# A change to a kernel

A Trainium2 kernel in raw Bass for eight cores. Each change is traced through the code before it is run; then its result is given, and at the end why.

## The inputs

From the reference program:

~~~python
kernel_name = 'mk_recurrent_d1_jaxref_2048_cb9241'
def setup_inputs(seed: int = 0):
    np.random.seed(seed)
    _w = jnp.asarray
    def _L0_attn_setup():
        import jax, jax.numpy as jnp
        import numpy as np
        B, L, DM, H, N = (4, 4096, 2048, 32, 128)
        HD = DM // H
        key = jax.random.key(seed)
        ks = jax.random.split(key, 6)
        x = jax.random.normal(ks[0], (B, L, DM), dtype=jnp.float32)
        Wx = jax.random.normal(ks[1], (DM, 2 * N + H), dtype=jnp.float32) * 0.02
        Wg = jax.random.normal(ks[2], (DM, DM), dtype=jnp.float32) * 0.02
        bg = jnp.zeros((DM,), dtype=jnp.float32)
        Wo = jax.random.normal(ks[3], (DM, DM), dtype=jnp.float32) * 0.02
        A = -1.0 + 0.1 * jax.random.normal(ks[4], (H, N), dtype=jnp.float32)
        Dp = jnp.ones((H,), dtype=jnp.float32)
        return {'x': x, 'Wx': Wx, 'Wg': Wg, 'bg': bg, 'Wo': Wo, 'A': A, 'Dp': Dp}
    _L0_attn_in = _L0_attn_setup()
    def _L0_ffn_setup():
        import jax, jax.numpy as jnp
        import numpy as np
        DIM = 2048
        INNER = 8192
        EPS_RMS = 1e-06
        EPS_Q = 1e-05
        def simple_rms_norm(x, dim):
            rms = jnp.sqrt(jnp.mean(x * x, axis=-1, keepdims=True) + EPS_RMS)
            return x / rms * dim ** (-0.5)
        def activation_quant(x):
            scale = 127.0 / jnp.clip(jnp.max(jnp.abs(x), axis=-1, keepdims=True), EPS_Q)
            return jnp.clip(jnp.round(x * scale), -128, 127) / scale
        def weight_quant(w):
            return jnp.sign(w) * jnp.mean(jnp.abs(w))
        def bit_linear(x, w, b, dim_in):
            x_norm = simple_rms_norm(x, dim_in)
            x_q = activation_quant(x_norm)
            w_q = weight_quant(w)
            return jnp.einsum('bsd,od->bso', x_q, w_q) + b
        key = jax.random.key(seed)
        k1, k2, k3, k4, k5 = jax.random.split(key, 5)
        bound1 = 1.0 / np.sqrt(DIM)
        bound2 = 1.0 / np.sqrt(INNER)
        return {'x': jax.random.normal(k1, (4, 2048, DIM), dtype=jnp.float32), 'w1': jax.random.uniform(k2, (INNER, DIM), jnp.float32, -bound1, bound1), 'b1': jax.random.uniform(k3, (INNER,), jnp.float32, -bound1, bound1), 'w2': jax.random.uniform(k4, (DIM, INNER), jnp.float32, -bound2, bound2), 'b2': jax.random.uniform(k5, (DIM,), jnp.float32, -bound2, bound2)}
    _L0_ffn_in = _L0_ffn_setup()
    _d = {
        "L0_attn_x": _L0_attn_in["x"],
        "L0_attn_Wx": _L0_attn_in["Wx"],
        "L0_attn_Wg": _L0_attn_in["Wg"],
        "L0_attn_bg": _L0_attn_in["bg"],
        "L0_attn_Wo": _L0_attn_in["Wo"],
        "L0_attn_A": _L0_attn_in["A"],
        "L0_attn_Dp": _L0_attn_in["Dp"],
        "L0_ffn_w1": _L0_ffn_in["w1"],
        "L0_ffn_b1": _L0_ffn_in["b1"],
        "L0_ffn_w2": _L0_ffn_in["w2"],
        "L0_ffn_b2": _L0_ffn_in["b2"],
    }
    _x0 = _d["L0_attn_x"]
    _d["L0_attn_x"] = jax.random.normal(jax.random.fold_in(jax.random.key(seed), 1), (4, 2048, 2048), dtype=_x0.dtype)
    del _x0
    return _d
~~~

## The kernel

This version passes the check below. Parts that the changes do not touch are left out, as marked.

~~~python
import numpy as np
import ml_dtypes
from contextlib import ExitStack
import concourse.bass as bass
import concourse.mybir as mybir
from concourse.bass_utils import run_bass_kernel_spmd
F32 = mybir.dt.float32
BF16 = mybir.dt.bfloat16
I32 = mybir.dt.int32
AF = mybir.ActivationFunctionType
ALU = mybir.AluOpType
AX = mybir.AxisListType
B_, T, D = 4, 2048, 2048
H, N, HD = 32, 128, 64
INNER = 8192
TOWN = 1024
NCORES = 8
SQD = float(np.sqrt(D))
MAGIC = 12582912.0
def build_program():
    nc = bass.Bass("TRN2", target_bir_lowering=False)
    def dram(name, shape, dt, kind="ExternalInput"):
        return nc.dram_tensor(name, shape, dt, kind=kind).ap()
    x_hbm = dram("x_sh", [T, D], F32)
    maskc_hbm = dram("maskc", [64, 1], F32)
    Wx_hbm = dram("Wx", [128, 16 * 320], F32)
    Wg_hbm = dram("Wg", [16, 128, 2048], F32)
    bgc_hbm = dram("bgc", [128, 16], F32)
    Wo_hbm = dram("Wo", [D, D], F32)
    At_hbm = dram("At", [N, H], F32)
    Dpc_hbm = dram("Dpc", [128, 16], F32)
    w1_hbm = dram("w1blk", [64, 128, 2048], F32)
    b1B_hbm = dram("b1B", [128, INNER], F32)
    w2_hbm = dram("w2blk", [64, 128, 2048], F32)
    b2B_hbm = dram("b2B", [128, D], F32)
    onehot_hbm = dram("onehot", [128, 95], F32)
    sel_hbm = dram("selst", [64, 16 * 128], BF16)
    bsel_hbm = dram("bsel", [64, H * 128], BF16)
    eyeb_hbm = dram("eyeb", [128, 128], BF16)
    out_hbm = dram("out", [TOWN, D], F32, "ExternalOutput")
    S1_hbm = dram("S1sc", [8, 16, 128, 512], F32, "Internal")
    S2_hbm = dram("S2sc", [24, 128, 512], F32, "Internal")
    s_hbm = dram("ssc", [32, 128, 512], F32, "Internal")
    al2_hbm = dram("al2sc", [1, 128], F32, "Internal")
    EARLY = [[(0, 0)], [(0, 1)], [(0, 2), (1, 0), (1, 1)], [(1, 2), (0, 3), (1, 3)],
             [(0, 4), (1, 4), (2, 0), (2, 1)], [(0, 5), (1, 5), (2, 2), (2, 3)],
             [(2, 4), (2, 5), (0, 6), (1, 6)], [(2, 6), (0, 7), (1, 7), (2, 7)]]
    NE = sum(len(tile) for tile in EARLY)
    GROUPS = [g for tile in EARLY for g in tile] + [(ib, t) for ib in range(3, 16) for t in range(8)]
    BLOCK_END = [max(n for n, g in enumerate(GROUPS) if g[0] == ib) + 1 for ib in range(16)]
    EVICT_MID = {2: (0,), 4: (4,), 5: (6,), 6: (10,), 7: (12,)}
    EVICT_END = {3: (2,), 5: (8,), 7: (14,)}
    EVICT_LAST = (16, 18, 20, 22)
    def early_groups(L):
        first = sum(len(g) for g in EARLY[:L])
        return range(first, first + len(EARLY[L]))
    def sign_of(n):
        return 4 * (n // 8 + 1) + (n % 8) // 2 if n % 2 == 0 and n // 8 < 15 else None
    def resum_of(n):
        return (n - 65) // 4 if n >= 65 and n % 4 == 1 else None
    def own_turn(n):
        return n - 32 if 32 <= n < 40 else None
    def other_factors_of(n):
        if n in (32, 36):
            return 8 + (n - 32) // 4
        return 10 + (n - 44) // 2 if 44 <= n < 56 and n % 2 == 0 else None
    def other_turn(n):
        return 8 + (n - 41) // 2 if 41 <= n < 56 and n % 2 else None
    def turn_of(n):
        return own_turn(n) if own_turn(n) is not None else other_turn(n)
    def proj_step(n):
        return n - 56 if 56 <= n < 60 else None
    U0 = 61
    def unit_of(n):
        return n - U0 if U0 <= n < U0 + 64 else None
    def weigh_of(n):
        return (n - U0 - 4) // 2 if n >= U0 + 4 and (n - U0) % 2 == 0 else None
    def ysum_of(n):
        return (n - U0 - 6) // 2 if n >= U0 + 6 and (n - U0) % 2 == 0 else None
    ROW_DVE = [0] + [2 * c for c in range(1, 16)]
    ROW_ACT = [0, 1, 3, 6, 8, 8, 10, 14, 18, 20, 22, 24, 24, 28, 32, 36]
    TURN_MID = {7: (0, 0), 8: (0, 2), 14: (1, 1), 15: (1, 3)}
    TURN_END = {7: (0, 1), 8: (0, 3), 13: (1, 0), 14: (1, 2)}
    def wo_ahead(t):
        return {2: range(0, 5), 3: range(7, 14), 4: range(16, 23), 5: range(25, 32)}.get(t, range(0))
    def wo_between(t, j):
        return {(2, 0): 5, (2, 2): 6, (3, 0): 14, (3, 2): 15, (4, 0): 23, (4, 2): 24}.get((t, j))
    WO_GELU = {(3, 1): (5, 6), (3, 3): (7, 8), (4, 1): (14, 15), (4, 3): (16, 17), (5, 1): (23, 24), (5, 3): (25, 26)}
    WO_SQUARE = {2: (0, 1), 3: (9, 10), 4: (18, 19), 5: (27, 28, 29, 30, 31)}
    WO_TURN = {(2, 3): (2, 3), (2, 7): (4,), (3, 1): (11,), (3, 3): (12,), (3, 7): (13,), (4, 1): (20,), (4, 3): (21,),
               (4, 7): (22,)}
    ORDER1 = [(q, True, False) for q in range(16)]
    for n in range(NE, 128):
        if sign_of(n) is not None:
            ORDER1.append((sign_of(n), True, True))
        if resum_of(n) is not None:
            ORDER1.append((resum_of(n), False, False))
    SIGNS1 = [sum(sg for _, sg, _ in ORDER1[:i + 1]) for i in range(len(ORDER1))]
    SUMS1 = [sum(sm for _, _, sm in ORDER1[:i + 1]) for i in range(len(ORDER1))]
    RESUMS1 = [sum(not sg for _, sg, _ in ORDER1[:i + 1]) for i in range(len(ORDER1))]
    PLACE1 = {q: i for i, (q, sg, _) in enumerate(ORDER1) if sg}
    REPLACE1 = {q: i for i, (q, sg, _) in enumerate(ORDER1) if not sg}
    ORDER2 = []
    for q in range(64):
        ORDER2.append((q, True, q < 48))
        if 16 <= q < 48 and q % 2:
            ORDER2.append((48 + (q - 16) // 2, False, True))
    SIGNS2 = [sum(s for _, s, _ in ORDER2[:i + 1]) for i in range(len(ORDER2))]
    SUMS2 = [sum(a for _, _, a in ORDER2[:i + 1]) for i in range(len(ORDER2))]
    PLACE2 = {q: i for i, (q, sign, _) in enumerate(ORDER2) if sign}
    LAST_SUM = max(i for i in range(len(ORDER2)) if ORDER2[i][2])
    def sums_upto(q):
        return [i for i in range(PLACE2[q] + 1) if ORDER2[i][2]]
    def f2_tile_end(db, t):
        return 8 * (16 * db + 15) + t + 1 if db < 3 else 8 * 60 + 4 * (t + 1)
    with ExitStack() as ctx:
        base = nc.sbuf_base
        base = (base + 31) // 32 * 32
        def sb(name, at, cols, dt):
            return nc.alloc_sbuf_tensor_at(name, [128, cols], dt, offset=base + at)
        KB = 1024
        ls = sb("ls", 0, 48, F32)
        magic = sb("magic", 192, 1, F32)
        qsm = sb("qsm", 256, 128, F32)
        eyeb = sb("eyeb_t", 768, 128, BF16)
        At = sb("At_t", 1024, 32, F32)
        Dpc = sb("Dpc_t", 1152, 16, F32)
        bgc = sb("bgc_t", 1216, 16, F32)
        onehot = sb("onehot_t", 1280, 95, F32)
        a1col = sb("a1col", 1664, 24, F32)
        alphas = sb("alphas", 1760, 4, F32)
        aw1 = sb("aw1", 206 * KB, 128, F32)
        onesf = sb("onesf", 206 * KB + 512, 128, F32)
        hs = sb("hs", 207 * KB + 512, 24, F32)
        maskc = sb("maskc_t", 207 * KB + 608, 1, F32)
        pexp = sb("pexp", 207 * KB + 640, 2, F32)
        bnb = sb("bnb", 207 * KB + 672, 24, F32)
        etmp = sb("etmp", 4 * KB, 512, F32)
        sl = [sb("sl0", 6 * KB, 16 * 512, BF16), sb("sl1", 118 * KB, 16 * 512, BF16),
              sb("sl2", 70 * KB, 16 * 512, BF16), sb("sl3", 86 * KB, 16 * 512, BF16)]
# ... lines 141 to 163 left out
        yfB = sb("yfB", 158 * KB, 16 * TOWN, BF16)
        b1B = sb("b1B_t", 6 * KB, INNER, F32)
        row = sb("row", 102 * KB, INNER, F32)
        k2c = [sb(f"k2c{i}", (134 + 2 * i) * KB, 1024, BF16) for i in range(4)]
        sqd = sb("sqd", 134 * KB, 2048, BF16)
        sev = [sb("sev0", 140 * KB, 512, F32), sb("sev1", 2 * KB, 512, F32), sb("sev2", 4 * KB, 512, F32)]
        WoB = [sb(f"WoB{i}", at * KB, 16 * 256, BF16) for i, at in enumerate((142, 150, 190, 198))]
        k2T = [sb(f"k2T{t}", at * KB, INNER, BF16) for t, at in enumerate((38, 54, 70, 86, 142, 158, 174, 190))]
# ... lines 172 to 181 left out
        pm = ctx.enter_context(nc.psum_tensor("pm", [128, 4096], F32))
        pmb = pm.bitcast(BF16)
        def S(name):
            return ctx.enter_context(nc.semaphore(name))
# ... lines 186 to 195 left out
        w1_in = [S(f"w1_in{i}") for i in range(3)]
        sgn1, abs1, f1_done = S("sgn1"), S("abs1"), S("f1_done")
        ev1_dve, ev1_act = S("ev1_dve"), S("ev1_act")
        s1_out = [S(f"s1_out{i}") for i in range(4)]
# ... lines 200 to 207 left out
        pg_done, pyb_done, gt_done, sf_done, yf_done = S("pg_done"), S("pyb_done"), S("gt_done"), S("sf_done"), S("yf_done")
        row_in = [S(f"row_in{i}") for i in range(4)]
        z_done, ge_done, sq2_done, mx_done = S("z_done"), S("ge_done"), S("sq2_done"), S("mx_done")
        hst, pw2_done = S("row_stat"), S("pw2_done")
        q1_done, q2_done, tp_done, tev_done = S("q1_done"), S("q2_done"), S("tp_done"), S("tev_done")
        wo_in = [S(f"wo_in{i}") for i in range(2)]
        wo_done, sev_done = S("wo_done"), S("sev_done")
        s_out = [S(f"s_out{i}") for i in range(3)]
        w2_in, w2p_in = [S(f"w2_in{i}") for i in range(3)], [S(f"w2p_in{i}") for i in range(3)]
        sgn2, abs2, f2_done = S("sgn2"), S("abs2"), S("f2_done")
# ... lines 218 to 228 left out
        def bank(b):
            return pm[:, b * 512:(b + 1) * 512]
        def bank_bf(b):
            return pmb[:, b * 1024:(b + 1) * 1024]
        def w2_ready(i):
            first = PLACE2[48]
            if i < first:
                return w2_in[i % 3], 16 * (i // 3 + 1)
            return w2p_in[i % 3], 16 * ((i - first) // 3 + 1)
        def s_place(v):
            return sin[v % 4] if v < 24 else sin8[v - 24]
        def x_place(v):
            return xin[v % 4] if v < 24 else xin8[v - 24] if v < 28 else xin[v - 28]
        def s_ready(v):
            return (s_in[v % 4], 16 * (v // 4 + 1)) if v < 24 else (s8_in[v - 24], 16)
        def x_ready(v):
            return (xf_in[v % 4], 16 * (v // 4 + 1)) if v < 24 else (x8_in[v - 24], 16)
        def wg_place(c):
            return c if c < 3 else (3, 4, 0)[c % 3]
        def wg_ready(c):
            return wg_in[c % 3], 16 * (c // 3 + 1)
        def gate_banks(c):
            return pm[:, 3072:4096] if c % 2 else pm[:, 0:1024]
        def spread_banks():
            return pm[:, 1024:2048]
        def sl_of(ib):
            return sl[ib] if ib < 4 else sl[ib % 2]
        def xl_ready(L):
            if L < 3:
                return xh_in[L], 16
            if L < 8:
                return xo_in[L % 3], 16 * (L // 3)
            return x_in[L % 2], 16 * ((L - 8) // 2 + 1)
        def x_tile(L):
            return xo[L % 3] if L < 8 else xt[L % 2]
        def normed_tile(L):
            return xno[L] if L < 8 else xnb[L % 2]
        def w1_ready(i):
            return w1_in[i % 3], 16 * (i // 3 + 1)
        def wo_place(p):
            return WoB[p] if p < 2 else WoB[2 + p % 2]
        def wo_bank(u):
            return bank((0, 1, 2, 3, 6, 7)[u % 6])
        def k2c_place(n):
            return k2c[n % 4] if n < 16 else k2c[n % 3]
        def by_chunks(dst, i, half):
            return dst.rearrange("p (k t) -> p k t", k=16)[:, 8 * half:8 * half + 8, i * 128:(i + 1) * 128]
        def src_bank(b):
            return bank_bf(b).rearrange("p (k t) -> p k t", k=8)
        @block.sync
        def _(e):
            def x_first(L):
                e.dma_start(out=xo[L][:], in_=x_hbm[TOWN + L * 128:TOWN + (L + 1) * 128, :]).then_inc(xh_in[L], 16)
            for i, (q, sign, summed) in enumerate(ORDER1):
                if i in (0, 2, 4):
                    x_first(i // 2)
                if i >= 3:
                    e.wait_ge(sgn1, SIGNS1[i - 3])
                    if SUMS1[i - 3]:
                        e.wait_ge(abs1, SUMS1[i - 3])
                    if RESUMS1[i - 3]:
                        e.wait_ge(resum1, RESUMS1[i - 3])
                e.dma_start(out=w1f[i % 3][:], in_=w1_hbm[q]).then_inc(w1_in[i % 3], 16)
            e.wait_ge(f1_done, 128)
            for i in range(4):
                e.wait_ge(s1_out[i], 16 * 32)
            e.wait_ge(sgn1, 64)
            e.wait_ge(abs1, 48)
            e.wait_ge(resum1, 16)
            for t in range(8):
                for c in range(4):
                    if t == 0:
                        e.dma_start(out=b1B[:, c * 2048:(c + 1) * 2048],
                                    in_=b1B_hbm[:, c * 2048:(c + 1) * 2048]).then_inc(row_in[c], 16)
                    else:
                        e.wait_ge(q2_done, 8 * (t - 1) + 2 * c + 2)
                    e.dma_start(out=row[:, c * 2048:(c + 1) * 2048].rearrange("p (b i) -> p b i", b=4),
                                in_=S1_hbm[t, 4 * c:4 * c + 4].rearrange("b p i -> p b i")).then_inc(row_in[c], 16)
            e.wait_ge(z_done, 32)
            def b2_load(db):
                e.dma_start(out=b2B[db % 2][:], in_=b2B_hbm[:, db * 512:(db + 1) * 512]).then_inc(b2_in[db % 2], 16)
            def final_loads(v):
                db, t = v // 8, v % 8
                if v in (8, 16):
                    e.wait_ge(fz_done, v)
                    b2_load(db + 1)
                if v == 0:
                    for i in range(8):
                        e.wait_ge(S2_out[i], 16 * 3)
                if db < 3:
                    if v >= 6:
                        e.wait_ge(o_out[v % 6], 16 * (v // 6))
                    e.dma_start(out=zb[v % 6][:], in_=S2_hbm[v]).then_inc(z_in[v % 6], 16)
                    if v >= 4:
                        e.wait_ge(ms_done, v - 3)
                elif v == 24:
                    e.wait_ge(sgn2, 64)
                e.dma_start(out=s_place(v)[:], in_=s_hbm[v]).then_inc(s_ready(v)[0], 16)
                if 4 <= v < 24:
                    e.wait_ge(ax_done, v - 3)
                if v == 28:
                    e.wait_ge(ax_done, 24)
                e.dma_start(out=x_place(v)[:],
                            in_=x_hbm[TOWN + t * 128:TOWN + (t + 1) * 128, db * 512:(db + 1) * 512]
                            ).then_inc(x_ready(v)[0], 16)
            def store_out(v):
                e.wait_ge(ax_done, v + 1)
                e.dma_start(out=out_hbm[(v % 8) * 128:(v % 8 + 1) * 128, (v // 8) * 512:(v // 8 + 1) * 512],
                            in_=zb[v % 6][:]).then_inc(o_out[v % 6], 16)
            for i in range(PLACE2[48]):
                if i >= 3:
                    e.wait_ge(sgn2, SIGNS2[i - 3])
                    e.wait_ge(abs2, SUMS2[i - 3])
                e.dma_start(out=w2f[i % 3][:], in_=w2_hbm[ORDER2[i][0]]).then_inc(w2_in[i % 3], 16)
                if i == 8:
                    e.wait_ge(q2_done, 64)
                    for j in range(3):
                        e.wait_ge(s_out[j], 16 * (11, 11, 10)[j])
                    b2_load(0)
                    b2_load(1)
            for v in range(32):
                final_loads(v)
                if v >= 3:
                    store_out(v - 3)
            for v in range(29, 32):
                store_out(v)
            for b in range(6):
                e.wait_ge(o_out[b], 16 * (6 if b < 2 else 5))
        @block.scalar
        def _(e):
            e.dma_start(out=eyeb[:], in_=eyeb_hbm).then_inc(eye_in, 16)
            def sign1(q):
                ib, i = q // 4, PLACE1[q]
                if q % 4 == 0 and ib >= 4:
                    e.wait_ge(f1_done, BLOCK_END[ib - 4 if ib < 6 else ib - 2])
                e.wait_ge(*w1_ready(i))
                e.activation(out=sl_of(ib)[:, (q % 4) * 2048:(q % 4 + 1) * 2048], in_=w1f[i % 3][:],
                             func=AF.Sign).then_inc(sgn1, 1)
            def resum(q):
                i = REPLACE1[q]
                e.wait_ge(*w1_ready(i))
                e.activation(out=w1f[i % 3][:], in_=w1f[i % 3][:], func=AF.Abs,
                             accum_out=aw1[:, q:q + 1]).then_inc(resum1, 1)
            def store1(n):
                ib, t = GROUPS[n]
                e.wait_ge((ev1_dve, ev1_act)[n % 2], n // 2 + 1)
                e.dma_start(out=S1_hbm[t, ib], in_=ev1[n % 4][:]).then_inc(s1_out[n % 4], 16)
            def evict1(n):
                if n % 2:
                    e.wait_ge(f1_done, n + 1)
                    if n >= 4:
                        e.wait_ge(s1_out[n % 4], 16 * (n // 4))
                    e.activation(out=ev1[n % 4][:], in_=bank(n % 4), func=AF.Copy).then_inc(ev1_act, 1)
                    store1(n - 1)
                    store1(n)
            def normed(L):
                o = 24 * (L % 2)
                e.wait_ge(nb_done, L + 1)
                if L >= 10:
                    e.wait_ge(tr_done, 2 * (L - 1))
                elif L >= 8:
                    e.wait_ge(v_done, 8)
                    e.wait_ge(xn_done, 8)
                e.activation(out=normed_tile(L)[:], in_=x_tile(L)[:], func=AF.Identity, scale=ls[:, o + 10:o + 11],
                             bias=ls[:, o + 12:o + 13]).then_inc(xn_done, 1)
            def evict_xn(L):
                if L == 0:
                    e.wait_ge(f1_done, max(BLOCK_END[2:4]))
                if L == 8:
                    e.wait_ge(tr_done, 16)
                e.wait_ge(tr_done, 2 * L + 1)
                e.activation(out=by_chunks(xnT_ow if L < 8 else xnT_ot, L % 8, 0), in_=src_bank(4),
                             func=AF.Copy).then_inc(evx_a, 1)
            def evict_odd(n):
                e.wait_ge(f1_done, n + 1)
                if n >= 4:
                    e.wait_ge(s1_out[n % 4], 16 * (n // 4))
                e.activation(out=ev1[n % 4][:], in_=bank(n % 4), func=AF.Copy).then_inc(ev1_act, 1)
            def evict_k1(L):
                for half in range(2):
                    e.wait_ge(trk_done, 2 * L + half + 1)
                    e.activation(out=by_chunks(k1T, L, half), in_=src_bank(6 + half), func=AF.Copy).then_inc(evk, 1)
# ... lines 411 to 428 left out
                if L == 5:
                    for dst, src in ((At[:], At_hbm), (Dpc[:], Dpc_hbm), (bgc[:], bgc_hbm), (onehot[:], onehot_hbm),
                                     (maskc[:64], maskc_hbm)):
                        e.dma_start(out=dst, in_=src).then_inc(const_in, 16)
            for n in early_groups(7):
                evict1(n)
            def project(p):
                idx = (2, 3, 0, 1)[p]
                c0 = idx * 512
                e.wait_ge(pB_done, p + 1)
                if p == 0:
                    e.wait_ge(xn_done, 16)
                e.activation(out=eB[:, c0:c0 + 512], in_=bank(6), func=AF.Exp).then_inc(eB_set, 1)
                e.wait_ge(pE_done, p + 1)
                if p >= 1:
                    e.wait_ge(lo_set, p)
                if idx < 2:
                    e.activation(out=etmp[:64], in_=bank(7)[:64], func=AF.Exp, bias=maskc[:64, 0:1]).then_inc(e_set, 1)
                else:
                    e.activation(out=etmp[:64], in_=bank(7)[:64], func=AF.Exp).then_inc(e_set, 1)
            def unit(r):
                h, d, a = r // 2, d_t[r % 6], a_t[r % 3]
                e.wait_ge(dm_done, r + 1)
                e.activation(out=d[:], in_=d[:], func=AF.Ln, bias=1.0).then_inc(ln_done, 1)
                e.wait_ge(ln_done, r + 1)
                if r >= 3:
                    e.wait_ge(sc_done, r - 2)
                e.activation(out=a[:], in_=d[:], func=AF.Exp, scale=At[:, h:h + 1]).then_inc(ex_done, 1)
                e.wait_ge(ex_done, r + 1)
                e.activation(out=d[:], in_=d[:], func=AF.Square).then_inc(dd_done, 1)
            for n in range(NE, 128):
                L, p, r = other_factors_of(n), proj_step(n), unit_of(n)
                if n == NE:
                    e.wait_ge(const_in, 16 * 5)
                if L is not None:
                    normed(L)
                if p is not None:
                    project(p)
                if r is not None:
                    unit(r)
                if sign_of(n) is not None:
                    sign1(sign_of(n))
                if resum_of(n) is not None:
                    resum(resum_of(n))
                if turn_of(n) is not None:
                    evict_xn(turn_of(n))
                evict1(n)
            def wo_evict(u):
                e.wait_ge(wo_done, u + 1)
                if u >= 3:
                    e.wait_ge(s_out[u % 3], 16 * (u // 3))
                e.activation(out=sev[u % 3][:], in_=wo_bank(u), func=AF.Copy).then_inc(sev_done, 1)
                e.wait_ge(sev_done, u + 1)
                p, t = u // 4, 2 * (u % 4)
                e.dma_start(out=s_hbm[8 * (p // 2) + t:8 * (p // 2) + t + 2, :, 256 * (p % 2):256 * (p % 2) + 256
                                      ].rearrange("t p c -> p t c"),
                            in_=sev[u % 3].rearrange("p (t c) -> p t c", t=2)).then_inc(s_out[u % 3], 16)
            def gelu(t, c):
                rc = row[:, c * 2048:(c + 1) * 2048]
                e.wait_ge(z_done, 4 * t + c + 1)
                e.activation(out=rc, in_=rc, func=AF.Gelu).then_inc(ge_done, 1)
            def square(t, c):
                n = 4 * t + c
                e.wait_ge(ge_done, n + 1)
                if n >= 1:
                    e.wait_ge(sq2_done, n)
                if c == 0 and t >= 1:
                    e.wait_ge(hst, 6 * t)
                if c == 0 and t >= 2:
                    e.wait_ge(tp_done, 8 * t)
                e.activation(out=k2T[t][:, 0:2048] if t < 2 else sqd[:], in_=row[:, c * 2048:(c + 1) * 2048],
                             func=AF.Square, accum_out=hs[:, c:c + 1]).then_inc(sq2_done, 1)
            def evict_k2(t, p):
                n = 8 * t + p
                if p == 0 and t == 4:
                    e.wait_ge(wo_done, 8)
                if p == 0 and t == 5:
                    e.wait_ge(wo_done, 32)
                e.wait_ge(tp_done, n + 1)
                e.activation(out=k2T[t][:, p * 1024:(p + 1) * 1024], in_=bank_bf(4 + n % 2), func=AF.Copy).then_inc(tev_done, 1)
            def row_step(j):
                t, i = j // 16, j % 16
                if i < 4:
                    gelu(t, i)
                elif i < 8:
                    square(t, i - 4)
                else:
                    evict_k2(t, i - 8)
            for c in range(16):
                e.wait_ge(pg_done, c + 1)
                e.activation(out=gate_banks(c), in_=gate_banks(c), func=AF.Sigmoid, bias=bgc[:, c:c + 1]).then_inc(gt_done, 1)
                for j in range(ROW_ACT[c - 1] if c else 0, ROW_ACT[c]):
                    row_step(j)
            for t in range(2, 8):
                for c in range(4):
                    if t > 2:
                        gelu(t, c)
                    for u in WO_GELU.get((t, c), ()):
                        wo_evict(u)
                for c in range(4):
                    square(t, c)
                if t == 7:
                    for q in range(2):
                        e.wait_ge(w2_in[q], 16)
                        e.activation(out=sg2[q][:], in_=w2f[q][:], func=AF.Sign).then_inc(sgn2, 1)
                for u in WO_SQUARE.get(t, ()):
                    wo_evict(u)
                if t >= 4:
                    e.wait_ge(hst, 6 * t + 6)
# ... lines 538 to 549 left out
            def silu(v):
                e.wait_ge(fz_done, v + 1)
                e.activation(out=zb[v % 6][:], in_=zb[v % 6][:], func=AF.Silu).then_inc(si_done, 1)
            for db in range(4):
# ... lines 554 to 564 left out
                if db < 3:
                    for t in range(1, 8, 2):
# ... lines 567 to 570 left out
                        else:
                            for i in range(2):
                                e.wait_ge(s_out[i], 16 * 11)
                        e.activation(out=zb8[v % 8][:], in_=bank(t), func=AF.Copy).then_inc(ev2_act, 1)
            for v in range(22, 32):
                silu(v)
        @block.vector
        def _(e):
            ns = 0
            e.memset(onesf[:], 1.0).then_inc(ones_set, 1)
            def abs_sum1(q):
                i = PLACE1[q]
                e.wait_ge(*w1_ready(i))
                e.reduce_sum(out=aw1[:, q:q + 1], in_=w1f[i % 3][:], axis=AX.X, apply_absolute_value=True).then_inc(abs1, 1)
            def evict1(n):
                if n % 2 == 0:
                    e.wait_ge(f1_done, n + 1)
                    if n >= 4:
                        e.wait_ge(s1_out[n % 4], 16 * (n // 4))
                    e.tensor_copy(ev1[n % 4][:], bank(n % 4)).then_inc(ev1_dve, 1)
            def evict_xn(L):
                e.wait_ge(tr_done, 2 * L + 2)
                if L == 0:
                    e.wait_ge(f1_done, max(BLOCK_END[2:4]))
                e.tensor_copy(by_chunks(xnT_ow if L < 8 else xnT_ot, L % 8, 1), src_bank(5)).then_inc(evx_d, 1)
            def moments(L):
                o = 24 * (L % 2)
                e.wait_ge(*xl_ready(L))
                for j in range(4):
                    e.bn_stats(out=bnb[:, 6 * j:6 * j + 6], in_=x_tile(L)[:, j * 512:(j + 1) * 512]).then_inc(bn_done, 1)
                e.wait_ge(bn_done, 5 * L + 4)
                if L >= 2:
                    e.wait_ge(xn_done, L - 1)
                e.bn_aggr(out=ls[:, o + 4:o + 6], in_=bnb[:]).then_inc(bn_done, 1)
                e.wait_ge(bn_done, 5 * L + 5)
            for L in range(8):
                o = 24 * (L % 2)
                def c_(i, w=1):
                    return ls[:, o + i:o + i + w]
# ... lines 610 to 645 left out
            def other_factors(L):
                o = 24 * (L % 2)
                moments(L)
                e.tensor_scalar(out=ls[:, o + 7:o + 8], in0=ls[:, o + 5:o + 6], scalar1=1e-5, scalar2=None,
                                op0=ALU.add).then_inc(pin_done, 1)
            def other_bias(L):
                o = 24 * (L % 2)
                e.wait_ge(pw_done, L + 1)
                e.scalar_tensor_tensor(out=ls[:, o + 12:o + 13], in0=ls[:, o + 4:o + 5], scalar=-1.0,
                                       in1=ls[:, o + 10:o + 11], op0=ALU.mult, op1=ALU.mult).then_inc(nb_done, 1)
            def project(p):
                idx = (2, 3, 0, 1)[p]
                c0 = idx * 512
                e.wait_ge(e_set, p + 1)
                e.tensor_copy(ehl[:64, c0:c0 + 512], etmp[:64]).then_inc(hi_set, 1)
                e.wait_ge(hi_set, p + 1)
                e.tensor_sub(ehl[32:64, c0:c0 + 512], etmp[32:64], ehl[32:64, c0:c0 + 512]).then_inc(lo_set, 1)
                if idx >= 2:
                    e.wait_ge(pC_done, p + 1)
                    e.tensor_copy(Cfm[:, p * 512:(p + 1) * 512], bank(6)).then_inc(C_set, 1)
            def product(r):
                if r == 0:
                    e.wait_ge(eB_set, 4)
                    e.wait_ge(pE_done, 4)
                if r >= 6:
                    if r % 2:
                        e.wait_ge(py_done, (r - 5) // 2)
                    else:
                        e.wait_ge(sc_done, r - 4)
                half = r % 2
                e.wait_ge(pu_done, r + 1)
                e.tensor_mul(d_t[r % 6][:], eB[:, half * TOWN:(half + 1) * TOWN], pm[:, 2048:3072]).then_inc(dm_done, 1)
            def scan(r):
                d = d_t[r % 6]
                e.wait_ge(ex_done, r + 1)
                e.wait_ge(dd_done, r + 1)
                if r % 2:
                    e.wait_ge(sc_done, r)
                e.tensor_tensor_scan(out=d[:], data0=a_t[r % 3][:], data1=d[:],
                                     initial=d_t[(r - 1) % 6][:, TOWN - 1:TOWN] if r % 2 else 0.0,
                                     op0=ALU.mult, op1=ALU.add).then_inc(sc_done, 1)
            def weigh(h):
                e.wait_ge(sc_done, 2 * h + 2)
                if h == 0:
                    e.wait_ge(C_set, 2)
                d = d_t[(2 * h + 1) % 6]
                e.tensor_mul(d[:], d[:], Cfm[:]).then_inc(yp_done, 1)
# ... lines 693 to 719 left out
            def z_step(t, c):
                rc = row[:, c * 2048:(c + 1) * 2048]
                e.wait_ge(row_in[c], 16 * (t + 2))
                e.scalar_tensor_tensor(out=rc, in0=rc, scalar=a1col[:, t:t + 1], in1=b1B[:, c * 2048:(c + 1) * 2048],
                                       op0=ALU.mult, op1=ALU.add).then_inc(z_done, 1)
            def largest(t, c):
                e.wait_ge(ge_done, 4 * t + c + 1)
                e.reduce_max(out=hs[:, 4 + c:5 + c], in_=row[:, c * 2048:(c + 1) * 2048], axis=AX.X,
                             apply_absolute_value=True).then_inc(mx_done, 1)
# ... lines 729 to 745 left out
            def rounding(t, c):
                rc = row[:, c * 2048:(c + 1) * 2048]
                if t >= 4 and c % 2:
                    e.wait_ge(q1a_done, 2 * (t - 4) + c // 2 + 1)
                else:
# ... lines 751 to 761 left out
            def row_step(j):
                t, i = j // 13, j % 13
                if i < 4:
                    z_step(t, i)
                elif i < 8:
                    largest(t, i - 4)
                elif i == 8:
                    row_factors(t)
                else:
                    rounding(t, i - 9)
            for c in range(16):
# ... lines 773 to 780 left out
                if c == 0:
# ... lines 782 to 784 left out
                    e.wait_ge(al_v, 2)
                for j in range(ROW_DVE[c - 1] if c else 0, ROW_DVE[c]):
                    row_step(j)
            for j in range(ROW_DVE[15], 13 * 8):
                row_step(j)
            done = 0
            for db in range(3):
# ... lines 792 to 800 left out
                for t in range(0, 8, 2):
# ... lines 802 to 805 left out
                    else:
                        for i in range(2):
                            e.wait_ge(s_out[i], 16 * 11)
                    e.tensor_copy(zb8[v % 8][:], bank(t)).then_inc(ev2_dve, 1)
            e.wait_ge(al2_in, 16)
# ... lines 811 to 815 left out
            def times_s(v):
                e.wait_ge(si_done, v + 1)
                e.wait_ge(*s_ready(v))
                e.tensor_mul(zb[v % 6][:], zb[v % 6][:], s_place(v)[:]).then_inc(ms_done, 1)
            def plus_x(v):
                e.wait_ge(ms_done, v + 1)
                e.wait_ge(*x_ready(v))
                e.tensor_add(zb[v % 6][:], zb[v % 6][:], x_place(v)[:]).then_inc(ax_done, 1)
# ... lines 824 to 843 left out
        def _(e):
            def group1(n):
                ib, t = GROUPS[n]
                if n >= 4:
                    e.wait_ge((ev1_dve, ev1_act)[n % 2], n // 2 - 1)
                if n < 32:
                    e.wait_ge(evk, 2 * (t + 1))
                for k in range(16):
                    if k % 4 == 0 and (n < NE or t == 0):
                        e.wait_ge(sgn1, 4 * ib + k // 4 + 1)
                    m = e.matmul(bank(n % 4), k1T[:, k * TOWN + t * 128:k * TOWN + (t + 1) * 128],
                                 sl_of(ib)[:, k * 512:(k + 1) * 512], start=(k == 0), stop=(k == 15))
                m.then_inc(f1_done, 1)
            def turn(L):
                e.wait_ge(xn_done, L + 1)
                for half in range(2):
                    if L >= 1:
                        e.wait_ge((evx_a, evx_d)[half], L)
                    for k in range(8 * half, 8 * half + 8):
                        m = e.transpose(bank_bf(4 + half)[:, (k % 8) * 128:(k % 8 + 1) * 128],
                                        normed_tile(L)[:, k * 128:(k + 1) * 128], eyeb[:])
                    m.then_inc(tr_done, 1)
# ... lines 866 to 900 left out
            def spread(r):
                h, half = r // 2, r % 2
                if r == 0:
                    e.wait_ge(lo_set, 4)
                    e.wait_ge(sel_in, 32)
                else:
                    e.wait_ge(dm_done, r)
                for tc in range(2):
                    m = e.matmul(bank(4 + tc), bsel[:64, h * 128:(h + 1) * 128],
                                 ehl[:64, half * TOWN + tc * 512:half * TOWN + (tc + 1) * 512], start=True, stop=True)
                m.then_inc(pu_done, 1)
            def y_sum(h):
                if h == 0:
                    e.wait_ge(eB_set, 4)
                    e.wait_ge(e_set, 4)
                e.wait_ge(yp_done, h + 1)
                for tc in range(2):
                    m = e.matmul(bank(6 + tc)[:64], onehot[:, 31 - h:95 - h],
                                 d_t[(2 * h + 1) % 6][:, tc * 512:(tc + 1) * 512], start=(h == 0), stop=(h == H - 1))
                m.then_inc(py_done, 1)
            def gate(c):
# ... lines 922 to 929 left out
                for k in range(16):
                    for tc in range(2):
                        m = e.matmul(gate_banks(c)[:, tc * 512:(tc + 1) * 512], WgB[wg_place(c)][:, k * 128:(k + 1) * 128],
                                     xnT_ow[:, k * TOWN + tc * 512:k * TOWN + (tc + 1) * 512],
                                     start=(k == 0), stop=(k == 15))
                    if k == 7 and c in TURN_MID:
                        turn_rows(*TURN_MID[c])
                m.then_inc(pg_done, 1)
# ... lines 938 to 945 left out
            def turn_rows(t, j):
                for n in (8 * t + 2 * j, 8 * t + 2 * j + 1):
                    e.wait_ge(q2_done, n + 1)
                    if n >= 2:
                        e.wait_ge(tev_done, n - 1)
                    if n == 0:
                        e.wait_ge(al_v, 2)
                    for k in range(8):
                        m = e.transpose(bank_bf(4 + n % 2)[:, k * 128:(k + 1) * 128], k2c_place(n)[:, k * 128:(k + 1) * 128],
                                        eyeb[:])
                    m.then_inc(tp_done, 1)
# ... lines 957 to 979 left out
            def wo_group(u):
# ... lines 981 to 983 left out
                if u % 4 == 0:
                    e.wait_ge(wo_in[p % 2], 16 * (p // 2 + 1))
                if u >= 6:
                    e.wait_ge(sev_done, u - 5)
                for h in range(2):
                    t = 2 * (u % 4) + h
                    for k in range(16):
                        m = e.matmul(wo_bank(u)[:, h * 256:(h + 1) * 256], yfB[:, k * TOWN + t * 128:k * TOWN + (t + 1) * 128],
                                     wo_place(p)[:, k * 256:(k + 1) * 256], start=(k == 0), stop=(k == 15))
                m.then_inc(wo_done, 1)
            for t in range(2, 8):
# ... lines 995 to 1000 left out
            def group2(q, t):
                db, g = q // 16, q % 16
                if q == 0:
                    e.wait_ge(tev_done, 64)
                    e.wait_ge(sev_done, 32)
                elif g == 0:
                    e.wait_ge((ev2_dve, ev2_act)[t % 2], 4 * (db - 1) + t // 2 + 1)
                for c in range(4):
                    ic = 4 * g + c
                    m = e.matmul(bank(t), k2T[t][:, ic * 128:(ic + 1) * 128], sg2[q % 4][:, c * 512:(c + 1) * 512],
                                 start=(ic == 0), stop=(ic == 63))
                m.then_inc(f2_done, 1)
# ... lines 1013 to 1021 left out
        def _(e):
            def x_load(L):
                r0 = TOWN + L * 128 if L < 8 else (L - 8) * 128
                e.dma_start(out=x_tile(L)[:], in_=x_hbm[r0:r0 + 128, :]).then_inc(xl_ready(L)[0], 16)
            e.memset(pexp[:], -0.5).then_inc(exp_set, 1)
            e.memset(magic[:], MAGIC).then_inc(magic_set, 1)
            for L in range(16):
                o = 24 * (L % 2)
                w = 2 if L < 8 else 1
                e.wait_ge(pin_done, 2 * (L + 1) if L < 8 else L + 9)
                if L == 0:
                    e.wait_ge(exp_set, 1)
                else:
                    e.wait_ge(pw_done, L)
                e.tensor_tensor(out=ls[:, o + 10:o + 10 + w], in0=ls[:, o + 7:o + 7 + w], in1=pexp[:, 0:w],
                                op=ALU.pow).then_inc(pw_done, 1)
                if 1 <= L <= 5:
                    e.wait_ge(v_done, L)
                    e.wait_ge(xn_done, L)
                    x_load(L + 2)
                elif L == 7:
                    e.wait_ge(v_done, 7)
                    e.wait_ge(xn_done, 7)
                    x_load(8)
                    e.wait_ge(v_done, 8)
                    e.wait_ge(xn_done, 8)
                    x_load(9)
                    e.wait_ge(k1_done, 8)
                    e.wait_ge(trk_done, 16)
                    e.dma_start(out=WxB[:], in_=Wx_hbm).then_inc(wx_in, 16)
                elif 8 <= L < 14:
                    e.wait_ge(xn_done, L + 1)
                    x_load(L + 2)
            e.wait_ge(tr_done, 32)
            e.wait_ge(xn_done, 16)
            e.dma_start(out=bsel[:64], in_=bsel_hbm).then_inc(sel_in, 16)
            e.dma_start(out=selst[:64], in_=sel_hbm).then_inc(sel_in, 16)
            def wg_load(c):
                e.dma_start(out=WgB[wg_place(c)][:], in_=Wg_hbm[c]).then_inc(wg_ready(c)[0], 16)
            e.wait_ge(pE_done, 4)
            wg_load(0)
            e.wait_ge(sc_done, 60)
            wg_load(1)
            e.wait_ge(py_done, 30)
            wg_load(2)
            e.wait_ge(yp_done, 32)
            for c in (3, 4):
                e.wait_ge(*wg_ready(c - 3))
                wg_load(c)
            def wo_load(p):
                if p >= 4:
                    e.wait_ge(wo_done, 4 * (p - 1))
                if p >= 2:
                    e.wait_ge(wo_in[p % 2], 16 * (p // 2))
                e.dma_start(out=wo_place(p).rearrange("p (k c) -> p k c", k=16),
                            in_=Wo_hbm[:, p * 256:(p + 1) * 256].rearrange("(k p) c -> p k c", p=128)
                            ).then_inc(wo_in[p % 2], 16)
            def row_power(t):
                e.wait_ge(hst, 6 * t + 3)
                if t >= 1:
                    e.wait_ge(pw2_done, t)
                e.tensor_tensor(out=hs[:, 10:11], in0=hs[:, 11:12], in1=pexp[:, 0:1], op=ALU.pow).then_inc(pw2_done, 1)
            for c in range(5, 16):
                e.wait_ge(pg_done, c - 2 if c >= 6 else 1)
                e.wait_ge(*wg_ready(c - 3))
                wg_load(c)
                if c == 6:
                    e.wait_ge(py_done, 32)
                    wo_load(0)
                    wo_load(1)
                if c in (8, 14):
                    row_power(0 if c == 8 else 1)
            e.wait_ge(pg_done, 16)
            e.wait_ge(pyb_done, 16)
            wo_load(2)
            wo_load(3)
            row_power(2)
            wo_load(4)
            row_power(3)
            wo_load(5)
            row_power(4)
            wo_load(6)
            wo_load(7)
            for t in range(5, 8):
                row_power(t)
            def spill(db):
                for t in range(8):
                    v = 8 * db + t
                    e.wait_ge((ev2_dve, ev2_act)[t % 2], 4 * db + t // 2 + 1)
                    e.dma_start(out=S2_hbm[v], in_=zb8[v % 8][:]).then_inc(S2_out[v % 8], 16)
            def w2_load(i):
                e.wait_ge(sgn2, SIGNS2[i - 3])
                e.wait_ge(abs2, SUMS2[i - 3])
                e.dma_start(out=w2f[i % 3][:], in_=w2_hbm[ORDER2[i][0]]).then_inc(w2p_in[i % 3], 16)
            spill(0)
            spill(1)
            for q in range(48, 51):
                w2_load(PLACE2[q])
            e.wait_ge(al2_v, 1)
            e.dma_start(out=al2_hbm.rearrange("o p -> p o"), in_=alphas[:, 1:2]).then_inc(al2_out, 16)
            e.wait_ge(al2_out, 16)
            e.dma_start(out=al2B[:], in_=al2_hbm.broadcast_to([128, 128])).then_inc(al2_in, 16)
            spill(2)
            for q in range(51, 64):
                w2_load(PLACE2[q])
    return nc
def host_inputs(full):
    x = np.asarray(full["L0_attn_x"], np.float32)
    Wx = np.asarray(full["L0_attn_Wx"], np.float32)
    WxP = np.concatenate([Wx[:, :N], Wx[:, 2 * N:], Wx[:, 2 * N:], Wx[:, N:2 * N]], axis=1)
    WxP = np.ascontiguousarray(WxP.reshape(16, 128, 320).transpose(1, 0, 2)).reshape(128, 16 * 320)
    Wg = np.asarray(full["L0_attn_Wg"], np.float32)
    Wgb = np.ascontiguousarray(Wg.reshape(16, 128, 16, 128).transpose(2, 1, 0, 3)).reshape(16, 128, 2048)
    bg = np.asarray(full["L0_attn_bg"], np.float32)
    Wo = np.ascontiguousarray(np.asarray(full["L0_attn_Wo"], np.float32))
    A = np.asarray(full["L0_attn_A"], np.float32)
    Dp = np.asarray(full["L0_attn_Dp"], np.float32)
    w1 = np.asarray(full["L0_ffn_w1"], np.float32)
    b1 = np.asarray(full["L0_ffn_b1"], np.float32)
    w2 = np.asarray(full["L0_ffn_w2"], np.float32)
    b2 = np.asarray(full["L0_ffn_b2"], np.float32)
    At = np.ascontiguousarray(A.T)
    Dpc = np.ascontiguousarray(np.repeat(Dp, HD).reshape(16, 128).T)
    bgc = np.ascontiguousarray(bg.reshape(16, 128).T)
    w1blk = np.ascontiguousarray(w1.reshape(16, 512, 4, 4, 128).transpose(0, 2, 4, 3, 1)).reshape(64, 128, 2048)
    w2blk = np.ascontiguousarray(w2.reshape(4, 512, 16, 4, 128).transpose(0, 2, 4, 3, 1)).reshape(64, 128, 2048)
    b1B = np.ascontiguousarray(np.broadcast_to(b1, (128, INNER)))
    b2B = np.ascontiguousarray(np.broadcast_to(b2, (128, D)))
    onehot = np.zeros((128, 95), np.float32)
    onehot[:, 31] = 1
    onehot[:, 63] = 1
    selst = np.zeros((64, 16, 128), ml_dtypes.bfloat16)
    for c in range(16):
        for p in range(128):
            h = (c * 128 + p) // HD
            selst[h, c, p] = 1
            selst[32 + h, c, p] = 1
    bsel = np.zeros((64, H, 128), ml_dtypes.bfloat16)
    for h in range(H):
        bsel[h, h, :] = 1
        bsel[32 + h, h, :] = 1
    eyeb = np.eye(128).astype(ml_dtypes.bfloat16)
    shared = dict(Wx=WxP, Wg=Wgb, bgc=bgc, Wo=Wo, At=At, Dpc=Dpc, w1blk=w1blk, b1B=b1B, w2blk=w2blk, b2B=b2B,
                  onehot=onehot, selst=selst.reshape(64, 16 * 128), bsel=bsel.reshape(64, H * 128), eyeb=eyeb)
    in_maps = []
    for c in range(NCORES):
        b, gg = c // 2, c % 2
        if gg == 1:
            xs = np.ascontiguousarray(x[b])
        else:
            xs = np.ascontiguousarray(
                np.concatenate([np.zeros((TOWN, D), np.float32), x[b, :TOWN]], axis=0))
        m = dict(shared)
        m["x_sh"] = xs
        m["maskc"] = np.full((64, 1), 0.0 if gg == 1 else -40.0, np.float32)
        in_maps.append(m)
    return in_maps
def assemble(results):
    out = np.empty((B_, T, D), np.float32)
    for c in range(NCORES):
        b, gg = c // 2, c % 2
        out[b, gg * TOWN:(gg + 1) * TOWN, :] = results[c]["out"]
    return out
def kernel(**inputs):
    in_maps = host_inputs(inputs)
    nc = build_program()
    res = run_bass_kernel_spmd(nc, in_maps, core_ids=list(range(NCORES)))
    return assemble(res.results)
~~~

## The check

Each version is built for the chip and then run in the instruction-level simulator with its race detector on. The run must end, and the outputs must be finite and agree with the reference within bounds. A version can fail by a data race, a semaphore race, a deadlock, NaN or inf, wrong values, a read of memory that it has not written, or a refusal by the build. The simulator fills memory that was never written with NaN and refuses most reads of bytes that still belong to an earlier tile.

## Change 1, to the kernel above

~~~diff
--- before.py
+++ after.py
@@ -26,7 +26,7 @@
     Wx_hbm = dram("Wx", [128, 16 * 320], F32)
     Wg_hbm = dram("Wg", [16, 128, 2048], F32)
     bgc_hbm = dram("bgc", [128, 16], F32)
-    Wo_hbm = dram("Wo", [D, D], F32)
+    Wo_hbm = dram("Wo", [8, 128, 16 * 256], F32)
     At_hbm = dram("At", [N, H], F32)
     Dpc_hbm = dram("Dpc", [128, 16], F32)
     w1_hbm = dram("w1blk", [64, 128, 2048], F32)
@@ -77,15 +77,16 @@
         return (n - U0 - 4) // 2 if n >= U0 + 4 and (n - U0) % 2 == 0 else None
     def ysum_of(n):
         return (n - U0 - 6) // 2 if n >= U0 + 6 and (n - U0) % 2 == 0 else None
-    ROW_DVE = [0] + [2 * c for c in range(1, 16)]
-    ROW_ACT = [0, 1, 3, 6, 8, 8, 10, 14, 18, 20, 22, 24, 24, 28, 32, 36]
+    ROW_DVE = [0, 1, 2, 4, 7, 10] + [2 * c for c in range(6, 16)]
+    ROW_ACT = [0, 1, 2, 3, 6, 8, 10, 14, 18, 20, 22, 24, 24, 28, 32, 36]
     TURN_MID = {7: (0, 0), 8: (0, 2), 14: (1, 1), 15: (1, 3)}
     TURN_END = {7: (0, 1), 8: (0, 3), 13: (1, 0), 14: (1, 2)}
     def wo_ahead(t):
         return {2: range(0, 5), 3: range(7, 14), 4: range(16, 23), 5: range(25, 32)}.get(t, range(0))
     def wo_between(t, j):
         return {(2, 0): 5, (2, 2): 6, (3, 0): 14, (3, 2): 15, (4, 0): 23, (4, 2): 24}.get((t, j))
-    WO_GELU = {(3, 1): (5, 6), (3, 3): (7, 8), (4, 1): (14, 15), (4, 3): (16, 17), (5, 1): (23, 24), (5, 3): (25, 26)}
+    WO_GELU = {(3, 0): (5,), (3, 1): (6,), (3, 2): (7,), (3, 3): (8,), (4, 0): (14,), (4, 1): (15,), (4, 2): (16,),
+               (4, 3): (17,), (5, 0): (23,), (5, 1): (24,), (5, 2): (25,), (5, 3): (26,)}
     WO_SQUARE = {2: (0, 1), 3: (9, 10), 4: (18, 19), 5: (27, 28, 29, 30, 31)}
     WO_TURN = {(2, 3): (2, 3), (2, 7): (4,), (3, 1): (11,), (3, 3): (12,), (3, 7): (13,), (4, 1): (20,), (4, 3): (21,),
                (4, 7): (22,)}
@@ -289,6 +290,11 @@
                     if RESUMS1[i - 3]:
                         e.wait_ge(resum1, RESUMS1[i - 3])
                 e.dma_start(out=w1f[i % 3][:], in_=w1_hbm[q]).then_inc(w1_in[i % 3], 16)
+            def b1_load(c):
+                e.dma_start(out=b1B[:, c * 2048:(c + 1) * 2048], in_=b1B_hbm[:, c * 2048:(c + 1) * 2048]).then_inc(row_in[c], 16)
+            e.wait_ge(f1_done, BLOCK_END[14])
+            b1_load(0)
+            b1_load(1)
             e.wait_ge(f1_done, 128)
             for i in range(4):
                 e.wait_ge(s1_out[i], 16 * 32)
@@ -297,10 +303,9 @@
             e.wait_ge(resum1, 16)
             for t in range(8):
                 for c in range(4):
-                    if t == 0:
-                        e.dma_start(out=b1B[:, c * 2048:(c + 1) * 2048],
-                                    in_=b1B_hbm[:, c * 2048:(c + 1) * 2048]).then_inc(row_in[c], 16)
-                    else:
+                    if t == 0 and c >= 2:
+                        b1_load(c)
+                    if t >= 1:
                         e.wait_ge(q2_done, 8 * (t - 1) + 2 * c + 2)
                     e.dma_start(out=row[:, c * 2048:(c + 1) * 2048].rearrange("p (b i) -> p b i", b=4),
                                 in_=S1_hbm[t, 4 * c:4 * c + 4].rearrange("b p i -> p b i")).then_inc(row_in[c], 16)
@@ -478,11 +483,6 @@
                 if u >= 3:
                     e.wait_ge(s_out[u % 3], 16 * (u // 3))
                 e.activation(out=sev[u % 3][:], in_=wo_bank(u), func=AF.Copy).then_inc(sev_done, 1)
-                e.wait_ge(sev_done, u + 1)
-                p, t = u // 4, 2 * (u % 4)
-                e.dma_start(out=s_hbm[8 * (p // 2) + t:8 * (p // 2) + t + 2, :, 256 * (p % 2):256 * (p % 2) + 256
-                                      ].rearrange("t p c -> p t c"),
-                            in_=sev[u % 3].rearrange("p (t c) -> p t c", t=2)).then_inc(s_out[u % 3], 16)
             def gelu(t, c):
                 rc = row[:, c * 2048:(c + 1) * 2048]
                 e.wait_ge(z_done, 4 * t + c + 1)
@@ -1073,9 +1073,13 @@
                     e.wait_ge(wo_done, 4 * (p - 1))
                 if p >= 2:
                     e.wait_ge(wo_in[p % 2], 16 * (p // 2))
-                e.dma_start(out=wo_place(p).rearrange("p (k c) -> p k c", k=16),
-                            in_=Wo_hbm[:, p * 256:(p + 1) * 256].rearrange("(k p) c -> p k c", p=128)
-                            ).then_inc(wo_in[p % 2], 16)
+                e.dma_start(out=wo_place(p)[:], in_=Wo_hbm[p]).then_inc(wo_in[p % 2], 16)
+            def s_store(u):
+                p, t = u // 4, 2 * (u % 4)
+                e.wait_ge(sev_done, u + 1)
+                e.dma_start(out=s_hbm[8 * (p // 2) + t:8 * (p // 2) + t + 2, :, 256 * (p % 2):256 * (p % 2) + 256
+                                      ].rearrange("t p c -> p t c"),
+                            in_=sev[u % 3].rearrange("p (t c) -> p t c", t=2)).then_inc(s_out[u % 3], 16)
             def row_power(t):
                 e.wait_ge(hst, 6 * t + 3)
                 if t >= 1:
@@ -1096,14 +1100,31 @@
             wo_load(2)
             wo_load(3)
             row_power(2)
+            for u in range(0, 5):
+                s_store(u)
             wo_load(4)
+            for u in range(5, 9):
+                s_store(u)
             row_power(3)
+            for u in range(9, 14):
+                s_store(u)
             wo_load(5)
+            for u in range(14, 18):
+                s_store(u)
             row_power(4)
+            for u in range(18, 23):
+                s_store(u)
             wo_load(6)
+            for u in range(23, 25):
+                s_store(u)
             wo_load(7)
-            for t in range(5, 8):
-                row_power(t)
+            for u in range(25, 27):
+                s_store(u)
+            row_power(5)
+            for u in range(27, 32):
+                s_store(u)
+            row_power(6)
+            row_power(7)
             def spill(db):
                 for t in range(8):
                     v = 8 * db + t
@@ -1133,7 +1154,8 @@
     Wg = np.asarray(full["L0_attn_Wg"], np.float32)
     Wgb = np.ascontiguousarray(Wg.reshape(16, 128, 16, 128).transpose(2, 1, 0, 3)).reshape(16, 128, 2048)
     bg = np.asarray(full["L0_attn_bg"], np.float32)
-    Wo = np.ascontiguousarray(np.asarray(full["L0_attn_Wo"], np.float32))
+    Wo = np.ascontiguousarray(np.asarray(full["L0_attn_Wo"], np.float32).reshape(16, 128, 8, 256).transpose(2, 1, 0, 3)
+                              ).reshape(8, 128, 16 * 256)
     A = np.asarray(full["L0_attn_A"], np.float32)
     Dp = np.asarray(full["L0_attn_Dp"], np.float32)
     w1 = np.asarray(full["L0_ffn_w1"], np.float32)
~~~

### Trace

1. The hunks in order.
 - `Wo_hbm` becomes `[8, 128, 16 * 256]`.
 - `ROW_DVE`, `ROW_ACT` and `WO_GELU` are re-timed.
 - On sync, `b1_load(0)` and `b1_load(1)` move ahead of `f1_done` 128, behind `BLOCK_END[14]`. They touch `b1B` and `row_in[0..1]`.
 - The store leaves `wo_evict` on ACT, together with its `sev_done` wait.
 - On Pool, `wo_load` becomes one contiguous copy, and `s_store(u)` is new (`sev`, `s_hbm`, `s_out`).
 - Pool's tail interleaves `s_store`, `wo_load` and `row_power`.
 - The host reorders Wo.

2. Wo layout. The old load put `Wo[k*128+p, pc*256+c]` at partition p, column k*256+c. The host's `reshape(16, 128, 8, 256).transpose(2, 1, 0, 3)` has axes (pc, p, k, c), flattened to `[8, 128, 4096]`. Slice `Wo_hbm[p]` has the same content and the shape of `WoB`. The copy casts F32 to BF16 and is still issued from Pool; the Trainium skill's DMA page ties casting to GpSimd. Closed.

3. Early `b1B` load. Is something still alive in those bytes?
 - `b1B` starts at 6 KiB, so chunks 0 and 1 cover 6 to 22 KiB, exactly `sl0` (16*512 BF16 = 16 KiB).
 - `EARLY` holds 1+1+3+3+4+4+4+4 = 24 groups, so NE = 24 and blocks 3 to 15 follow in order; `BLOCK_END[14]` = 120.
 - `sl_of(14)` is `sl[0]` and `sl_of(15)` is `sl[1]`, so the last reader of `sl0` is group 119.
 - The ACT writes reach those groups through `sgn1`, and sync waits `f1_done` 120.
 - A buffer in use throughout block 14 cannot share these bytes. The old load already ran with no wait on anything later in the scan and gate work.
 - Chunks 2 and 3 stay behind the old waits.

4. `row_in` counts. For c = 0 and 1 the b1 load gives 16 and the first row load 16. `z_step(0, c)` waits 32, which is both in full. For t = 1 it waits 48. Chunks 2 and 3 keep their old order. The counts hold.

5. Row tables. Could DVE and ACT now wait on each other?
 - DVE: c=1 z0; c=2 z1; c=3 z2 and z3; c=4 `largest` 0 to 2; c=5 `largest` 3, `row_factors(0)` and rounding 0. From c=6 the values are the old ones.
 - ACT: c=1 gelu0; c=2 gelu1; c=3 gelu2; c=4 gelu3, square 0 and 1; c=5 square 2 and 3; c=6 evictions 0 and 1, as before.
 - gelu3 at ACT c=4 needs z3 from DVE c=3. `largest` 3 at DVE c=5 needs gelu3.
 - `row_factors(0)` still falls in DVE c=5; its body is left out. Pool's `row_power(0)` at c=8 needs `pg_done` 6, i.e. gate 5, which precedes it.
 - `turn_rows(0, 0)` in gate 7 needs `q2_done` 2, from rounding 0 at c=5. No loop appears.

6. `WO_GELU`. Evictions 5, 6, 7 and 8 stay in order, one behind each gelu of t=3; t=4 and 5 likewise. Group 7 needs `sev_done` 2 and group 11 needs `sev_done` 6, both from earlier evictions.

7. Stores on Pool, first trips. `wo_evict(u)` waits `s_out[u % 3]` at 16*(u//3), the store of u-3. `s_store(u)` waits `sev_done` u+1, so data is ready before each store.
 - Stores 0 to 4 precede `wo_load(4)`, which waits `wo_done` 12. Group 11 needs `sev_done` 6, i.e. eviction 5, which needs store 2. Open.
 - Stores 5 to 8 need eviction 8 at gelu (3,3), whose own condition is store 5. Open.
 - `row_power(3)` follows. Evictions 9, 10 and 11 need stores 6, 7 and 8, all issued.

8. Middle trip. Stores 9 to 13 need eviction 13 at `WO_TURN` (3,7). The t=3 turn needs `row_power(3)`, already passed; eviction 13 needs store 10. Groups 14 and 15 belong to p=3, loaded by `wo_load(3)`. Then `wo_load(5)` waits `wo_done` 16, satisfied by group 15. Stores 14 to 17 need eviction 17 at (4,3), which needs store 14. `row_power(4)` follows. All open.

9. Next Pool trip: stores 18 to 22, and only then `wo_load(6)`.
 - `s_store(22)` waits `sev_done` 23, which eviction 22 supplies.
 - `WO_TURN` has `(4, 7): (22,)`, so ACT evicts 22 at step p=7 of the t=4 turn. The loop around it is left out. With ACT in program order, 22 comes after `evict_k2(4, 6)` wherever it stands around step 7.
 - `evict_k2(4, 6)` has n = 38 and waits `tp_done` 39. That comes from `turn_rows(4, 3)`, which does n = 38 and 39.
 - Question: can PE reach `turn_rows(4, 3)` before `wo_load(6)` is issued?

10. PE at t=4. `wo_ahead(4)` is groups 16 to 22, and `wo_between` gives `(4, 0): 23` and `(4, 2): 24`. The loop body is left out, but the key (4, 2) places group 24 beside `turn_rows(4, 2)`, hence before `turn_rows(4, 3)`.
 - Group 24 has u % 4 == 0, so it runs `e.wait_ge(wo_in[p % 2], 16 * (p // 2 + 1))`. With p = u//4 = 6, as in `wo_load`/`s_store` indexing, this is `wo_in[0]` at 64.
 - `wo_in[0]` has received p = 0, 2 and 4: 48. The fourth 16 comes only from `wo_load(6)`.
 - Pool issues `wo_load(6)` after `s_store(22)`.

 The ring is Pool at `s_store(22)` → ACT eviction 22 → `evict_k2(4, 6)` → PE `turn_rows(4, 3)` → PE group 24 → `wo_load(6)` → Pool. Before the change ACT stored, and Pool went from `row_power(4)` straight to `wo_load(6)`, waiting only `wo_done` 20, so the ring was absent.

11. Is there another way out of the ring? Eviction 21 at (4,3) needs only `turn_rows(4, 1)` and store 18, so stores 18 to 21 pass and Pool stops exactly at 22. No other engine increments `wo_in[0]`, and no other line increments `sev_done`. Timing does not matter, because every link is program order or a semaphore.

12. Remaining places, briefly. The `s_out` totals stay 11, 11 and 10 stores, matching the waits on sync. Stores 23 to 31 and `wo_load(7)` come later and are not reached.

13. Weighing. Layout, early b1 load and row tables close. The ring of steps 9 to 10 is met on every schedule, and no earlier fault appears. The left-out PE and ACT loops are the only uncertainty, and the table keys fix their order. The forecast is a hang in the t=4 turn, with Pool at `s_store(22)`, ACT at `evict_k2(4, 6)` and PE at group 24.

Verdict before the run: it deadlocks (chance of passing: 4 in 100).

### Result

The version deadlocked.

~~~text
DeadlockException: Deadlock detected!
simulate(): machine quiescent with 5 timeline(s) still parked — deadlock:
  Core 0: ACT waits for PE, PE waits for PL, PL waits for ACT.
  Core 0: ACT is stuck at I-2426 (EventSemaphore, just before kernel.py:508): tp_done (Sem182) is 38 and must be >= 39. PE I-10096 (Matmult, kernel.py:954) would add 1, but comes 43 instructions after I-10053, where PE is stuck; 25 more instructions would add to it.
  Core 0: PE is stuck at I-10053 (EventSemaphore, just before kernel.py:991): wo_in0 (Sem184) is 48 and must be >= 64. PL I-12941 (DMACopy, kernel.py:1076) would add 16, but comes 4 instructions after I-12937, where PL is stuck.
  Core 0: PL is stuck at I-12937 (EventSemaphore, just before kernel.py:1080): sev_done (Sem187) is 22 and must be >= 23. ACT I-2432 (Activation, kernel.py:485) would add 1, but comes 6 instructions after I-2426, where ACT is stuck; 9 more instructions would add to it.
  Core 0: DVE is stuck at I-4394 (EventSemaphore, just before kernel.py:727): ge_done (Sem175) is 20 and must be >= 21. ACT I-2434 (Activation, kernel.py:489) would add 1, but comes 8 instructions after I-2426, where ACT is stuck; 11 more instructions would add to it.
  Core 0: SP is stuck at I-502 (EventSemaphore, just before kernel.py:310): q2_done (Sem181) is 40 and must be >= 42. DVE I-4418 (TensorScalarPtr, kernel.py:760) would add 1, but comes 24 instructions after I-4394, where DVE is stuck; 23 more instructions would add to it.
~~~

## Trying a fix

Steps 9 and 10 found this ring: ACT at `tp_done` 38 of 39, PE at group 24 with `wo_in0` 48 of 64, Pool at `s_store(22)` with `sev_done` 22 of 23. The repair tried issues `wo_load(6)` before that store; directly after `row_power(4)` restores its old condition.

~~~diff
--- before.py
+++ after.py
@@ -1113,7 +1113,7 @@
                 s_store(u)
             row_power(4)
+            wo_load(6)
             for u in range(18, 23):
                 s_store(u)
-            wo_load(6)
             for u in range(23, 25):
                 s_store(u)
~~~

`wo_load(6)` needs `wo_done` 20; group 19 needs `sev_done` 14, from eviction 13, whose store 10 is already issued. Group 24 can then run, and eviction 22 follows. `wo_load(7)` needs group 23 and eviction 24, both ahead of group 28. Stores 27 to 31 follow `row_power(5)` without a ring. The remaining risk is a hidden race, chiefly of the early `b1B` load with a buffer in left-out lines; it looks small. Chance of passing: 88 in 100.

The patched version passed the check.

The run confirms that the ring is gone and shows no second fault; the patched version was not run on a chip. The patch cures the fault. Stores 18 to 21 now follow `wo_load(6)` in Pool's order, which the ring did not call for. By the same links, placing the load directly before `s_store(22)` would open the ring too; that was not run. No run tested the early `b1B` load alone.

## Why change 1 failed

The deciding rule comes from the code: every link of the ring is program order or a semaphore, so no timing opens it. Before the change ACT issued each store right after its own eviction, so Pool never held a load behind one. The Trainium skill's page on debugging hangs lists unsatisfiable semaphore waits as a cause, so a chip would hang too.

The trace in hindsight. The forecast was right. Steps 9 and 10 decided it and named the ring that the message gives.

Step 10, "waiting only `wo_done` 20": false; `wo_load(6)` also waits `wo_in[0]` at 16*(6//2) = 48, which load 4 meets, so the ring is unchanged.

Step 11, "needs only `turn_rows(4, 1)` and store 18": false; eviction 21 also waits `wo_done` 22, from group 21. The result shows it passed. Step 7 likewise calls store 5 the own condition of eviction 8, which also waits `wo_done` 9, from group 8.

Step 9 left the place of eviction 22 and step 10 the place of group 24 to left-out loops, inferred from table keys; the message confirms both. Step 3's claim about buffers sharing the early `b1B` bytes rests on left-out allocations. The patched version keeps that load, and its run reported no fault there.

To carry over. When stores move from one engine's queue to another that also issues loads, check for each store whether the compute step it waits on sits behind, on another engine, work that needs a load queued after that store.
